# Final result written back into the x1 buffer and stored from there, and the first two attention steps taken out of the hardware loops

A Trainium2 kernel in raw Bass, reviewed for correctness before it was run.

## The reference

~~~python
import numpy as np
import jax
import jax.numpy as jnp
def _softmax(x, axis=-1):
    return jax.nn.softmax(x, axis=axis)
def _gelu(x):
    return jax.nn.gelu(x, approximate=True)
def _silu(x):
    return jax.nn.silu(x)
def _sigmoid(x):
    return jax.nn.sigmoid(x)
def _layernorm(x, axis=-1, eps=1e-05):
    m = jnp.mean(x, axis=axis, keepdims=True)
    v = jnp.var(x, axis=axis, keepdims=True)
    return (x - m) / jnp.sqrt(v + eps)
def _scatter_add(tgt, idx, src, axis=0):
    return tgt.at[idx].add(src)
def _segment_sum(src, seg, n):
    return jax.ops.segment_sum(src, seg, n)
kernel_name = 'mk_cond_seq_d1_seqx_r8_8a38e0'
def setup_inputs(seed: int=0):
    np.random.seed(seed)
    _w = jnp.asarray
    def _rec_inputs():
        import jax
        import jax.numpy as jnp
        _rk = jax.random.key(seed)
        x = 7.22e-05 + 1 * jax.random.normal(jax.random.fold_in(_rk, 1), (128, 32, 128), jnp.float32)
        _lenS = 32 - jax.random.randint(jax.random.fold_in(_rk, 7), (128,), 0, max(1, 32 // 4) + 1, jnp.int32)
        _lenS2 = 32 - jax.random.randint(jax.random.fold_in(_rk, 8), (128,), 0, max(1, 32 // 4) + 1, jnp.int32)
        cond_1024 = 0.0061147 + 1.02565 * jax.random.normal(jax.random.fold_in(_rk, 11), (128, 128), jnp.float32)
        return (x, cond_1024)
    x, cond_1024 = _rec_inputs()
    def _L0_cond_setup():
        import jax, jax.numpy as jnp
        import numpy as np
        B, L, D, NH, MLP = (4, 256, 128, 16, 512)
        KD = D // NH
        EPS = 1e-05
        def layer_norm(x, scale=None):
            mu = jnp.mean(x, axis=-1, keepdims=True)
            var = jnp.var(x, axis=-1, keepdims=True)
            y = (x - mu) * jax.lax.rsqrt(var + EPS)
            return y * scale if scale is not None else y
        def rotary_pos_emb(x):
            dim, seq = (x.shape[-1], x.shape[-2])
            inv_freqs = 10000.0 ** (-jnp.arange(0, dim, 2, dtype=jnp.float32) / dim)
            grid = jnp.arange(seq, dtype=jnp.float32)[:, None] * inv_freqs[None, :]
            sin = jnp.repeat(jnp.sin(grid), 2, axis=-1)
            cos = jnp.repeat(jnp.cos(grid), 2, axis=-1)
            x1, x2 = (x[..., ::2], x[..., 1::2])
            xs = jnp.stack([-x2, x1], axis=-1).reshape(x.shape)
            return x * cos + xs * sin
        key = jax.random.key(seed)
        ks = jax.random.split(key, 11)
        def lin(k, fan_in, fan_out):
            return jax.random.normal(k, (fan_in, fan_out), jnp.float32) / np.sqrt(fan_in)
        return {'x': jax.random.normal(ks[0], (B, L, D), jnp.float32), 't_emb': jax.random.normal(ks[1], (B, 1, D), jnp.float32), 'w_scale': lin(ks[2], D, D), 'w_offset': lin(ks[3], D, D), 'wq': lin(ks[4], D, D), 'wk': lin(ks[5], D, D), 'wv': lin(ks[6], D, D), 'wo': lin(ks[7], D, D), 'mlp_ln_scale': jnp.ones((D,), jnp.float32), 'w1': lin(ks[8], D, MLP), 'w2': lin(ks[9], MLP, D)}
    _L0_cond_all = _L0_cond_setup()
    _L0_cond_in = {k: v for k, v in _L0_cond_all.items() if k in ('w_scale', 'w_offset', 'wq', 'wk', 'wv', 'wo', 'mlp_ln_scale', 'w1', 'w2')}
    del _L0_cond_all
    return {'x': x, 'cond_1024': cond_1024, 'L0_cond_w_scale': _L0_cond_in['w_scale'], 'L0_cond_w_offset': _L0_cond_in['w_offset'], 'L0_cond_wq': _L0_cond_in['wq'], 'L0_cond_wk': _L0_cond_in['wk'], 'L0_cond_wv': _L0_cond_in['wv'], 'L0_cond_wo': _L0_cond_in['wo'], 'L0_cond_mlp_ln_scale': _L0_cond_in['mlp_ln_scale'], 'L0_cond_w1': _L0_cond_in['w1'], 'L0_cond_w2': _L0_cond_in['w2']}
def reference(x, cond_1024, L0_cond_w_scale, L0_cond_w_offset, L0_cond_wq, L0_cond_wk, L0_cond_wv, L0_cond_wo, L0_cond_mlp_ln_scale, L0_cond_w1, L0_cond_w2):
    import jax
    import jax.numpy as jnp
    def _L0_cond_ref(x, t_emb, w_scale, w_offset, wq, wk, wv, wo, mlp_ln_scale, w1, w2):
        import jax, jax.numpy as jnp
        import numpy as np
        B, L, D, NH, MLP = (4, 256, 128, 16, 512)
        KD = D // NH
        EPS = 1e-05
        def layer_norm(x, scale=None):
            mu = jnp.mean(x, axis=-1, keepdims=True)
            var = jnp.var(x, axis=-1, keepdims=True)
            y = (x - mu) * jax.lax.rsqrt(var + EPS)
            return y * scale if scale is not None else y
        def rotary_pos_emb(x):
            dim, seq = (x.shape[-1], x.shape[-2])
            inv_freqs = 10000.0 ** (-jnp.arange(0, dim, 2, dtype=jnp.float32) / dim)
            grid = jnp.arange(seq, dtype=jnp.float32)[:, None] * inv_freqs[None, :]
            sin = jnp.repeat(jnp.sin(grid), 2, axis=-1)
            cos = jnp.repeat(jnp.cos(grid), 2, axis=-1)
            x1, x2 = (x[..., ::2], x[..., 1::2])
            xs = jnp.stack([-x2, x1], axis=-1).reshape(x.shape)
            return x * cos + xs * sin
        b, l, d = x.shape
        scale = t_emb @ w_scale
        offset = t_emb @ w_offset
        h = layer_norm(x) * scale + offset
        q = h @ wq / jnp.sqrt(jnp.asarray(d, h.dtype))
        q = q.reshape(b, l, NH, KD).transpose(0, 2, 1, 3)
        k = (h @ wk).reshape(b, l, NH, KD).transpose(0, 2, 1, 3)
        v = (h @ wv).reshape(b, l, NH, KD).transpose(0, 2, 1, 3)
        q = rotary_pos_emb(q)
        k = rotary_pos_emb(k)
        logits = jnp.einsum('bhik,bhjk->bhij', q, k)
        a = jax.nn.softmax(logits, axis=-1)
        y = jnp.einsum('bhij,bhjv->bhiv', a, v)
        y = y.transpose(0, 2, 1, 3).reshape(b, l, d)
        x = x + y @ wo
        h2 = layer_norm(x, mlp_ln_scale)
        h2 = jax.nn.gelu(h2 @ w1) @ w2
        return x + h2
    x = _L0_cond_ref(x, cond_1024[:, None, :], L0_cond_w_scale, L0_cond_w_offset, L0_cond_wq, L0_cond_wk, L0_cond_wv, L0_cond_wo, L0_cond_mlp_ln_scale, L0_cond_w1, L0_cond_w2)
    return x
_drawn_inputs = setup_inputs
def setup_inputs(seed=0):
    import zlib
    import numpy as np
    out = dict(_drawn_inputs(seed))
    spreads = {'L0_cond_mlp_ln_scale': (1.0, 0.2)}
    factors = {}
    for name, (base, spread) in spreads.items():
        noise = np.random.default_rng([zlib.crc32(name.encode()), seed]).standard_normal(out[name].shape)
        drawn = base * np.exp(spread * noise) if base else spread * noise
        out[name] = jnp.asarray(drawn.astype(out[name].dtype))
    for name, factor in factors.items():
        out[name] = (out[name] * factor).astype(out[name].dtype)
    return out
~~~

## The kernel before

This version passed the check below.

~~~python
from contextlib import ExitStack
import numpy as np
import concourse.bass as bass
from concourse import mybir
F32 = mybir.dt.float32
ALU = mybir.AluOpType
ACT = mybir.ActivationFunctionType
AX_X = mybir.AxisListType.X
P = 128
BATCH, SEQ, DIM = 128, 32, 128
HEADS = 16
HEAD_DIM = DIM // HEADS
HALF = HEAD_DIM // 2
HIDDEN = 512
CHUNKS = HIDDEN // P
EPS = 1e-5
TILE_BATCHES = P // SEQ
TILES = BATCH * SEQ // P
ST = 4
STEPS = TILES // ST
ST_TOKENS = ST * P
ST_BATCHES = ST * TILE_BATCHES
V_COLS = HEAD_DIM + 1
V_BLOCK = HEADS * V_COLS
ACT_HEADS = 7
def build(nc, x, cond, w_scale, w_offset, wqk, wv, wo, ln_scale, w1, w2, rope, head_mask, identity, out):
    ctx = ExitStack()
    with ctx:
        def sb(name, shape):
            return ctx.enter_context(nc.sbuf_tensor(name, shape, F32))
        def pb(name, cols):
            return ctx.enter_context(nc.psum_tensor(name, [P, cols], F32))
        def sem(name):
            return ctx.enter_context(nc.semaphore(name))
        x_sb = sb("x_sb", [P, TILES, DIM])
        x1_sb = sb("x1_sb", [P, TILES, DIM])
        cond_sb = sb("cond_sb", [P, DIM])
        wsc_sb = sb("wsc_sb", [P, DIM])
        wof_sb = sb("wof_sb", [P, DIM])
        wqk_sb = sb("wqk_sb", [P, 2 * DIM])
        wv_sb = sb("wv_sb", [P, DIM])
        wo_sb = sb("wo_sb", [P, DIM])
        lns_sb = sb("lns_sb", [P, 1])
        w1_sb = sb("w1_sb", [P, HIDDEN])
        w1s_sb = sb("w1s_sb", [P, HIDDEN])
        w2_sb = sb("w2_sb", [P, CHUNKS, DIM])
        rope_sb = sb("rope_sb", [P, 2, HEAD_DIM])
        mask_sb = sb("mask_sb", [P, HEADS])
        ident = sb("ident", [P, P])
        condT = sb("condT", [P, BATCH])
        scaleT = sb("scaleT", [P, BATCH])
        offT = sb("offT", [P, BATCH])
        eps_sb = sb("eps_sb", [P, ST])
        half_neg = sb("half_neg", [P, ST])
        stats = [sb(f"stats{u}", [P, ST, 6]) for u in range(2)]
        mv = [sb(f"mv{u}", [P, ST, 2]) for u in range(2)]
        veps = [sb(f"veps{u}", [P, ST]) for u in range(2)]
        rstd = [sb(f"rstd{u}", [P, ST]) for u in range(2)]
        xn = sb("xn", [P, ST, DIM])
        hs = sb("hs", [P, ST_TOKENS])
        hT = [sb(f"hT{u}", [P, ST_TOKENS]) for u in range(2)]
        rope_a = sb("rope_a", [P, ST * 2 * DIM])
        rope_b = sb("rope_b", [P, ST * 2 * DIM])
        qk_rot = sb("qk_rot", [P, ST * 2 * DIM])
        qT = [sb(f"qT{u}", [P, ST_TOKENS]) for u in range(2)]
        kT = sb("kT", [P, ST_TOKENS])
        k_spread = [sb(f"k_spread{u}", [P, HEADS, ST_TOKENS]) for u in range(2)]
        v_diag = [sb(f"v_diag{u}", [P, ST, TILE_BATCHES, HEADS, V_COLS]) for u in range(2)]
        neg_max = [sb(f"neg_max{u}", [P, HEADS]) for u in range(2)]
        shifted = [sb(f"shifted{u}", [P, HEADS * SEQ]) for u in range(2)]
        expd = [sb(f"expd{u}", [P, HEADS * SEQ]) for u in range(2)]
        eT = [sb(f"eT{u}", [P, HEADS * SEQ]) for u in range(2)]
        recip = sb("recip", [P, ST * HEADS])
        y_sb = sb("y_sb", [P, ST_TOKENS])
        yT = sb("yT", [P, ST_TOKENS])
        gelu = [sb(f"gelu{u}", [P, CHUNKS, ST_TOKENS]) for u in range(2)]
        out_sb = [sb(f"out_sb{u}", [P, ST, DIM]) for u in range(2)]
        bank_t = pb("bank_t", 512)
        bank_v = pb("bank_v", 512)
        bank_qk = pb("bank_qk", 1024)
        bank_log = [pb(f"bank_log{u}", 512) for u in range(2)]
        bank_pv = [pb(f"bank_pv{u}", 512) for u in range(2)]
        hidden_bank = [bank_qk[:, 0:512], bank_qk[:, 512:1024], bank_log[0][:, :], bank_log[1][:, :]]
        s_x_first = sem("x_first")
        s_x_rest = sem("x_rest")
        s_setup = sem("setup_loaded")
        s_attn_w = sem("attn_weights_loaded")
        s_mlp_w = sem("mlp_weights_loaded")
        s_half = sem("exponent_set")
        s_vzero = sem("v_diag_zeroed")
        s_vones = sem("v_diag_ones")
        s_condT_ps = sem("condT_in_psum")
        s_condT = sem("condT_ready")
        s_mod_ps = sem("modulation_in_psum")
        s_mod = sem("modulation_ready")
        s_w1s = sem("w1_scaled")
        s_stats = sem("stats_done")
        s_mv = sem("mean_var_done")
        s_veps = sem("var_eps_done")
        s_rstd = sem("rstd_ready")
        s_xn = sem("normed_ready")
        s_xnT = sem("normedT_in_psum")
        s_hs = sem("scaled_ready")
        s_hT = sem("hT_ready")
        s_qk = sem("qk_in_psum")
        s_v = sem("v_in_psum")
        s_rope = sem("rope_products_ready")
        s_rot = sem("qk_rotated")
        s_qkT = sem("qkT_in_psum")
        s_qT = sem("qT_ready")
        s_kT = sem("kT_ready")
        s_spread_a = sem("k_spread_by_act")
        s_spread_p = sem("k_spread_by_pool")
        s_vd = sem("v_diag_ready")
        s_log = sem("logits_in_psum")
        s_max = sem("max_done")
        s_shift = sem("logits_shifted")
        s_exp = sem("exp_done")
        s_eT = sem("expT_ready")
        s_pv = sem("pv_in_psum")
        s_recip = sem("recip_done")
        s_y = sem("y_normalised")
        s_yT = sem("yT_ready")
        s_wo = sem("proj_in_psum")
        s_x1 = sem("x1_ready")
        b_stats = sem("mlp_stats_done")
        b_mv = sem("mlp_mean_var_done")
        b_veps = sem("mlp_var_eps_done")
        b_rstd = sem("mlp_rstd_ready")
        b_n = sem("mlp_normed_ready")
        b_nT_ps = sem("mlp_normedT_in_psum")
        b_nT = sem("mlp_normedT_ready")
        b_h = sem("hidden_in_psum")
        b_g = sem("gelu_ready")
        b_o = sem("mlp_out_in_psum")
        b_res = sem("result_ready")
        b_store = [sem(f"result_stored{u}") for u in range(2)]
        x_t = x.rearrange("(t b) l d -> (b l) t d", b=TILE_BATCHES)
        out_t = out.rearrange("(t b) l d -> (b l) t d", b=TILE_BATCHES)
        block = ctx.enter_context(nc.Block())
        @block.sync
        def _(sp):
            sp.dma_start(x_sb[:, 0:ST, :], x_t[:, 0:ST, :]).then_inc(s_x_first, 16)
            sp.dma_start(ident[:, :], identity).then_inc(s_setup, 16)
            sp.dma_start(cond_sb[:, :], cond).then_inc(s_setup, 16)
            sp.dma_start(wsc_sb[:, :], w_scale).then_inc(s_setup, 16)
            sp.dma_start(wof_sb[:, :], w_offset).then_inc(s_setup, 16)
            sp.dma_start(wqk_sb[:, :], wqk).then_inc(s_attn_w, 16)
            sp.dma_start(wv_sb[:, :], wv).then_inc(s_attn_w, 16)
            sp.dma_start(rope_sb[:, :, :], rope).then_inc(s_attn_w, 16)
            sp.dma_start(mask_sb[:, :], head_mask).then_inc(s_attn_w, 16)
            sp.dma_start(wo_sb[:, :], wo).then_inc(s_attn_w, 16)
            sp.dma_start(x_sb[:, ST:TILES, :], x_t[:, ST:TILES, :]).then_inc(s_x_rest, 16)
            sp.dma_start(w1_sb[:, :], w1).then_inc(s_mlp_w, 16)
            sp.dma_start(lns_sb[:, :], ln_scale).then_inc(s_mlp_w, 16)
            sp.dma_start(w2_sb[:, :, :], w2.rearrange("(c p) n -> p c n", p=P)).then_inc(s_mlp_w, 16)
            with sp.Fori(0, STEPS // 2) as i:
                for u in range(2):
                    g = 2 * i + u
                    sp.wait_ge(b_res, g + 1)
                    sp.dma_start(out_t[:, bass.ds(ST * g, ST), :], out_sb[u][:, :, :]).then_inc(b_store[u], 16)
            for u in range(2):
                sp.wait_ge(b_store[u], 16 * (STEPS // 2))
        @block.vector
        def _(dve):
            def norm_stats(src, m, u, stats_sem):
                for t in range(ST):
                    last = nc.vector.bn_stats(stats[u][:, t, :], src[:, ST * m + t, :])
                last.then_inc(stats_sem, 1)
            def norm_aggregate(u, mv_sem):
                for t in range(ST):
                    last = nc.vector.bn_aggr(mv[u][:, t, :], stats[u][:, t, :])
                last.then_inc(mv_sem, 1)
            def normalise(m, u):
                dve.wait_ge(s_rstd, m + 1)
                dve.wait_ge(s_xnT, m)
                for t in range(ST):
                    last = nc.vector.tensor_scalar(xn[:, t, :], x_sb[:, ST * m + t, :], mv[u][:, t, 0:1],
                                                   rstd[u][:, t:t + 1], ALU.subtract, ALU.mult)
                last.then_inc(s_xn, 1)
            def modulate(m):
                dve.wait_ge(s_xnT, m + 1)
                dve.wait_ge(s_hT, m)
                nc.vector.tensor_tensor(
                    hs[:, :].rearrange("p (b l) -> p b l", l=SEQ),
                    bank_t[:, :].rearrange("p (b l) -> p b l", l=SEQ),
                    scaleT[:, bass.ds(ST_BATCHES * m, ST_BATCHES)].unsqueeze(2).to_broadcast([P, ST_BATCHES, SEQ]),
                    ALU.mult).then_inc(s_hs, 1)
            def rotate(m):
                n = ST * 2 * HEADS
                src = bank_qk[:, :].rearrange("p (n d) -> p n d", d=HEAD_DIM)
                a = rope_a[:, :].rearrange("p (n d) -> p n d", d=HEAD_DIM)
                b = rope_b[:, :].rearrange("p (n d) -> p n d", d=HEAD_DIM)
                dve.wait_ge(s_qk, m + 1)
                dve.wait_ge(s_rot, m)
                nc.vector.tensor_tensor(a, src, rope_sb[:, 0:1, :].to_broadcast([P, n, HEAD_DIM]), ALU.mult)
                nc.vector.tensor_tensor(b[:, :, 0:HALF], src[:, :, HALF:HEAD_DIM],
                                        rope_sb[:, 1:2, 0:HALF].to_broadcast([P, n, HALF]), ALU.mult)
                nc.vector.tensor_tensor(b[:, :, HALF:HEAD_DIM], src[:, :, 0:HALF],
                                        rope_sb[:, 1:2, HALF:HEAD_DIM].to_broadcast([P, n, HALF]),
                                        ALU.mult).then_inc(s_rope, 1)
            def shift(m, t, aggregate_m=None, aggregate_u=None):
                src = bank_log[t % 2][:, :].rearrange("p (h k) -> p h k", k=SEQ)
                if aggregate_m is not None:
                    dve.wait_ge(s_stats, aggregate_m + 1)
                dve.wait_ge(s_log, ST * m + t + 1)
                nc.vector.tensor_reduce(neg_max[t % 2][:, :], src, axis=AX_X, op=ALU.max,
                                        negate=True).then_inc(s_max, 1)
                if aggregate_m is not None:
                    norm_aggregate(aggregate_u, s_mv)
                if t >= 2:
                    dve.wait_ge(s_exp, ST * m + t - 1)
                else:
                    dve.wait_ge(s_exp, ST * m)
                dve.wait_ge(s_max, ST * m + t + 1)
                nc.vector.tensor_tensor(shifted[t % 2][:, :].rearrange("p (h k) -> p h k", k=SEQ), src,
                                        neg_max[t % 2][:, :].unsqueeze(2).to_broadcast([P, HEADS, SEQ]),
                                        ALU.add).then_inc(s_shift, 1)
            def transpose_exp(m, t):
                dve.wait_ge(s_exp, ST * m + t + 1)
                if t >= 2:
                    dve.wait_ge(s_pv, ST * m + t - 1)
                else:
                    dve.wait_ge(s_pv, ST * m)
                nc.vector.transpose(eT[t % 2][:, :], expd[t % 2][:, :]).then_inc(s_eT, 1)
            def divide(m, pair):
                n = 2 * TILE_BATCHES * 4
                src = bank_pv[pair][:, 0:n * V_COLS].rearrange("p (n c) -> p n c", c=V_COLS)
                rec = recip[:, n * pair:n * (pair + 1)]
                dve.wait_ge(s_pv, ST * m + 2 * pair + 2)
                nc.vector.reciprocal(rec.unsqueeze(2), src[:, :, HEAD_DIM:V_COLS]).then_inc(s_recip, 1)
                dve.wait_ge(s_recip, 2 * m + pair + 1)
                nc.vector.tensor_tensor(
                    y_sb[:, 2 * P * pair:2 * P * (pair + 1)].rearrange("p (n d) -> p n d", d=HEAD_DIM),
                    src[:, :, 0:HEAD_DIM], rec.unsqueeze(2).to_broadcast([P, n, HEAD_DIM]),
                    ALU.mult).then_inc(s_y, 1)
            def transpose_y(m):
                dve.wait_ge(s_y, 2 * m + 2)
                dve.wait_ge(s_wo, m)
                nc.vector.transpose(yT[:, :], y_sb[:, :]).then_inc(s_yT, 1)
            def residual(m):
                dve.wait_ge(s_wo, m + 1)
                nc.vector.tensor_tensor(x1_sb[:, bass.ds(ST * m, ST), :],
                                        bank_t[:, :].rearrange("p (t d) -> p t d", d=DIM),
                                        x_sb[:, bass.ds(ST * m, ST), :], ALU.add).then_inc(s_x1, 1)
            def body(m, u, ahead1, ahead2):
                if ahead2:
                    norm_stats(x_sb, m + 2, u, s_stats)
                    shift(m, 0, m + 2, u)
                    normalise(m + 2, u)
                else:
                    shift(m, 0)
                shift(m, 1)
                transpose_exp(m, 0)
                shift(m, 2)
                transpose_exp(m, 1)
                if ahead2:
                    modulate(m + 2)
                shift(m, 3)
                transpose_exp(m, 2)
                divide(m, 0)
                transpose_exp(m, 3)
                divide(m, 1)
                transpose_y(m)
                if ahead2:
                    rotate(m + 2)
                residual(m)
            nc.vector.memset(eps_sb[:, :], EPS).then_inc(s_half, 1)
            nc.vector.memset(half_neg[:, :], -0.5).then_inc(s_half, 1)
            for u in range(2):
                nc.vector.memset(v_diag[u][:, :, :, :, :], 0.0).then_inc(s_vzero, 1)
            dve.wait_ge(s_x_first, 16)
            norm_stats(x_sb, 0, 0, s_stats)
            dve.wait_ge(s_stats, 1)
            norm_aggregate(0, s_mv)
            dve.wait_ge(s_vzero, 2)
            for u in range(2):
                for b in range(TILE_BATCHES):
                    last = nc.vector.memset(
                        v_diag[u][SEQ * b:SEQ * (b + 1), :, b, :, HEAD_DIM:V_COLS], 1.0)
            last.then_inc(s_vones, 1)
            dve.wait_ge(s_condT_ps, 1)
            nc.vector.tensor_copy(condT[:, :], bank_pv[0][:, 0:BATCH]).then_inc(s_condT, 1)
            normalise(0, 0)
            dve.wait_ge(s_mod_ps, 2)
            nc.vector.tensor_copy(scaleT[:, :], bank_pv[0][:, 0:BATCH]).then_inc(s_mod, 1)
            nc.vector.tensor_copy(offT[:, :], bank_pv[0][:, BATCH:2 * BATCH]).then_inc(s_mod, 1)
            dve.wait_ge(s_mod, 2)
            modulate(0)
            dve.wait_ge(s_x_rest, 16)
            norm_stats(x_sb, 1, 1, s_stats)
            dve.wait_ge(s_stats, 2)
            norm_aggregate(1, s_mv)
            dve.wait_ge(s_attn_w, 80)
            rotate(0)
            normalise(1, 1)
            modulate(1)
            rotate(1)
            with dve.Fori(0, STEPS // 2 - 1) as i:
                for u in range(2):
                    body(2 * i + u, u, True, True)
            body(STEPS - 2, 0, True, False)
            body(STEPS - 1, 1, False, False)
            def mlp_normalise(g, u):
                dve.wait_ge(b_rstd, g + 1)
                dve.wait_ge(b_nT_ps, g)
                for t in range(ST):
                    last = nc.vector.tensor_scalar(xn[:, t, :], x1_sb[:, ST * g + t, :], mv[u][:, t, 0:1],
                                                   rstd[u][:, t:t + 1], ALU.subtract, ALU.mult)
                last.then_inc(b_n, 1)
            def mlp_norm(g, u):
                norm_stats(x1_sb, g, u, b_stats)
                dve.wait_ge(b_stats, g + 1)
                norm_aggregate(u, b_mv)
                mlp_normalise(g, u)
            def mlp_residual(g, u, reuse):
                dve.wait_ge(b_o, g + 1)
                if reuse is not None:
                    dve.wait_ge(b_store[u], reuse)
                nc.vector.tensor_tensor(out_sb[u][:, :, :], bank_pv[u][:, :].rearrange("p (t d) -> p t d", d=DIM),
                                        x1_sb[:, bass.ds(ST * g, ST), :], ALU.add).then_inc(b_res, 1)
            dve.wait_ge(s_mlp_w, 48)
            nc.vector.tensor_scalar(w1s_sb[:, :], w1_sb[:, :], lns_sb[:, 0:1], None, ALU.mult).then_inc(s_w1s, 1)
            dve.wait_ge(s_x1, STEPS)
            for g in range(3):
                mlp_norm(g, g % 2)
            with dve.Fori(0, STEPS // 2 - 2) as i:
                for u in range(2):
                    g = 2 * i + u
                    norm_stats(x1_sb, g + 3, 1 - u, b_stats)
                    dve.wait_ge(b_stats, g + 4)
                    mlp_residual(g, u, 16 * i)
                    norm_aggregate(1 - u, b_mv)
                    mlp_normalise(g + 3, 1 - u)
            mlp_norm(STEPS - 1, 1)
            for g in range(STEPS - 4, STEPS):
                mlp_residual(g, g % 2, 16 * (g // 2))
        @block.gpsimd
        def _(pool):
            def inv_sigma(m, u, mv_sem, veps_sem, rstd_sem):
                pool.wait_ge(mv_sem, m + 1)
                nc.gpsimd.tensor_tensor(veps[u][:, :].unsqueeze(2), mv[u][:, :, 1:2], eps_sb[:, :].unsqueeze(2),
                                        ALU.add).then_inc(veps_sem, 1)
                pool.wait_ge(veps_sem, m + 1)
                nc.gpsimd.tensor_tensor(rstd[u][:, :], veps[u][:, :], half_neg[:, :], ALU.pow).then_inc(rstd_sem, 1)
            def add_offset(m, u, reuse):
                pool.wait_ge(s_hs, m + 1)
                if reuse:
                    pool.wait_ge(s_v, m - 1)
                nc.gpsimd.tensor_tensor(
                    hT[u][:, :].rearrange("p (b l) -> p b l", l=SEQ),
                    hs[:, :].rearrange("p (b l) -> p b l", l=SEQ),
                    offT[:, bass.ds(ST_BATCHES * m, ST_BATCHES)].unsqueeze(2).to_broadcast([P, ST_BATCHES, SEQ]),
                    ALU.add).then_inc(s_hT, 1)
            def rotate_add(m):
                pool.wait_ge(s_rope, m + 1)
                pool.wait_ge(s_qkT, m)
                nc.gpsimd.tensor_tensor(qk_rot[:, :], rope_a[:, :], rope_b[:, :], ALU.add).then_inc(s_rot, 1)
            def spread(m, u, first, last_head, reuse):
                if first == ACT_HEADS:
                    pool.wait_ge(s_kT, m + 1)
                    if reuse:
                        pool.wait_ge(s_log, ST * (m - 1))
                    last = nc.gpsimd.tensor_tensor(k_spread[u][:, first, :], kT[:, :],
                                                   mask_sb[:, first:first + 1].to_broadcast([P, ST_TOKENS]), ALU.mult)
                    first += 1
                for h in range(first, last_head):
                    last = nc.gpsimd.tensor_scalar(k_spread[u][:, h, :], kT[:, :], mask_sb[:, h:h + 1], 0.0,
                                                   ALU.mult, ALU.add)
                if last_head == HEADS:
                    last.then_inc(s_spread_p, 1)
            mid = (ACT_HEADS + HEADS) // 2
            pool.wait_ge(s_half, 2)
            inv_sigma(0, 0, s_mv, s_veps, s_rstd)
            pool.wait_ge(s_mod, 2)
            add_offset(0, 0, False)
            inv_sigma(1, 1, s_mv, s_veps, s_rstd)
            rotate_add(0)
            add_offset(1, 1, False)
            pool.wait_ge(s_attn_w, 80)
            spread(0, 0, ACT_HEADS, HEADS, False)
            with pool.Fori(0, STEPS // 2 - 1) as i:
                for u in range(2):
                    m = 2 * i + u
                    rotate_add(m + 1)
                    inv_sigma(m + 2, u, s_mv, s_veps, s_rstd)
                    spread(m + 1, 1 - u, ACT_HEADS, mid, True)
                    add_offset(m + 2, u, True)
                    spread(m + 1, 1 - u, mid, HEADS, True)
            rotate_add(STEPS - 1)
            spread(STEPS - 1, 1, ACT_HEADS, HEADS, True)
            with pool.Fori(0, STEPS // 2) as i:
                for u in range(2):
                    inv_sigma(2 * i + u, u, b_mv, b_veps, b_rstd)
        @block.scalar
        def _(act):
            def place_v(m, u, reuse):
                act.wait_ge(s_v, m + 1)
                if reuse:
                    act.wait_ge(s_pv, ST * (m - 1))
                for b in range(TILE_BATCHES):
                    rows = slice(SEQ * b, SEQ * (b + 1))
                    last = nc.scalar.activation(
                        v_diag[u][rows, :, b, :, 0:HEAD_DIM],
                        bank_v[rows, :].rearrange("p (t h d) -> p t h d", h=HEADS, d=HEAD_DIM), ACT.Copy)
                last.then_inc(s_vd, 1)
            def evict_qkT(m, u, reuse):
                act.wait_ge(s_qkT, m + 1)
                if reuse:
                    act.wait_ge(s_log, ST * (m - 1))
                nc.scalar.activation(qT[u][:, :], bank_qk[:, 0:512], ACT.Copy,
                                     scale=float(DIM) ** -0.5).then_inc(s_qT, 1)
                act.wait_ge(s_spread_p, m)
                act.wait_ge(s_spread_a, m)
                nc.scalar.activation(kT[:, :], bank_qk[:, 512:1024], ACT.Copy).then_inc(s_kT, 1)
            def spread(m, u, first, last_head):
                if first == 0:
                    act.wait_ge(s_kT, m + 1)
                for h in range(first, last_head):
                    last = nc.scalar.activation(k_spread[u][:, h, :], kT[:, :], ACT.Copy,
                                                scale=mask_sb[:, h:h + 1])
                if last_head == ACT_HEADS:
                    last.then_inc(s_spread_a, 1)
            def exponentiate(m, t):
                act.wait_ge(s_shift, ST * m + t + 1)
                if t >= 2:
                    act.wait_ge(s_eT, ST * m + t - 1)
                else:
                    act.wait_ge(s_eT, ST * m)
                nc.scalar.activation(expd[t % 2][:, :], shifted[t % 2][:, :], ACT.Exp).then_inc(s_exp, 1)
            mid = ACT_HEADS // 2
            act.wait_ge(s_vones, 1)
            place_v(0, 0, False)
            act.wait_ge(s_attn_w, 80)
            evict_qkT(0, 0, False)
            spread(0, 0, 0, ACT_HEADS)
            with act.Fori(0, STEPS // 2 - 1) as i:
                for u in range(2):
                    m = 2 * i + u
                    exponentiate(m, 0)
                    place_v(m + 1, 1 - u, True)
                    exponentiate(m, 1)
                    evict_qkT(m + 1, 1 - u, True)
                    spread(m + 1, 1 - u, 0, mid)
                    exponentiate(m, 2)
                    spread(m + 1, 1 - u, mid, ACT_HEADS)
                    exponentiate(m, 3)
            m = STEPS - 2
            exponentiate(m, 0)
            place_v(m + 1, 1, True)
            exponentiate(m, 1)
            evict_qkT(m + 1, 1, True)
            spread(m + 1, 1, 0, mid)
            exponentiate(m, 2)
            spread(m + 1, 1, mid, ACT_HEADS)
            exponentiate(m, 3)
            for t in range(ST):
                exponentiate(STEPS - 1, t)
            def evict_nT(g):
                act.wait_ge(b_nT_ps, g + 1)
                act.wait_ge(b_h, CHUNKS * g)
                nc.scalar.activation(hT[0][:, :], bank_t[:, :], ACT.Copy).then_inc(b_nT, 1)
            def gelus(g, u, reuse):
                for c in range(CHUNKS):
                    act.wait_ge(b_h, CHUNKS * g + c + 1)
                    if reuse and c == 0:
                        act.wait_ge(b_o, g - 1)
                    nc.scalar.activation(gelu[u][:, c, :], hidden_bank[c], ACT.Gelu_apprx_tanh).then_inc(b_g, 1)
            act.wait_ge(s_v, STEPS)
            evict_nT(0)
            gelus(0, 0, False)
            evict_nT(1)
            gelus(1, 1, False)
            with act.Fori(1, STEPS // 2) as i:
                for u in range(2):
                    evict_nT(2 * i + u)
                    gelus(2 * i + u, u, True)
        @block.tensor
        def _(pe):
            def transpose_norm(m, reuse):
                pe.wait_ge(s_xn, m + 1)
                pe.wait_ge(s_hs, m)
                if reuse:
                    pe.wait_ge(s_x1, m - 2)
                for t in range(ST):
                    last = nc.tensor.transpose(bank_t[:, P * t:P * (t + 1)], xn[:, t, :], ident[:, :])
                last.then_inc(s_xnT, 1)
            def project(m, u):
                pe.wait_ge(s_hT, m + 1)
                pe.wait_ge(s_kT, m)
                pe.wait_ge(s_qT, m)
                for t in range(ST):
                    last = nc.tensor.matmul(bank_qk[:, 2 * DIM * t:2 * DIM * (t + 1)], hT[u][:, P * t:P * (t + 1)],
                                            wqk_sb[:, :], start=True, stop=True)
                last.then_inc(s_qk, 1)
                pe.wait_ge(s_vd, m)
                for t in range(ST):
                    last = nc.tensor.matmul(bank_v[:, DIM * t:DIM * (t + 1)], hT[u][:, P * t:P * (t + 1)],
                                            wv_sb[:, :], start=True, stop=True)
                last.then_inc(s_v, 1)
            def transpose_qk(m):
                pe.wait_ge(s_rot, m + 1)
                for j in range(2):
                    for t in range(ST):
                        c = 2 * DIM * t + DIM * j
                        last = nc.tensor.transpose(bank_qk[:, 512 * j + P * t:512 * j + P * (t + 1)],
                                                   qk_rot[:, c:c + DIM], ident[:, :])
                last.then_inc(s_qkT, 1)
            def logits(m, u, t):
                if t == 0:
                    pe.wait_ge(s_qT, m + 1)
                    pe.wait_ge(s_spread_a, m + 1)
                    pe.wait_ge(s_spread_p, m + 1)
                if t >= 2:
                    pe.wait_ge(s_shift, ST * m + t - 1)
                else:
                    pe.wait_ge(s_shift, ST * m)
                for b in range(TILE_BATCHES):
                    c = P * t + SEQ * b
                    last = nc.tensor.matmul(bank_log[t % 2][SEQ * b:SEQ * (b + 1), :], qT[u][:, c:c + SEQ],
                                            k_spread[u][:, :, c:c + SEQ], start=True, stop=True)
                last.then_inc(s_log, 1)
            def weigh(m, u, t):
                if t == 0:
                    pe.wait_ge(s_vd, m + 1)
                    pe.wait_ge(s_y, 2 * m)
                pe.wait_ge(s_eT, ST * m + t + 1)
                for g in range(4):
                    for j in range(4):
                        h = 4 * j + g
                        base = (t % 2) * TILE_BATCHES * 4 * V_COLS
                        dst = bank_pv[t // 2][SEQ * j:SEQ * (j + 1), base:base + TILE_BATCHES * 4 * V_COLS]
                        dst = dst.rearrange("p (b g c) -> p b g c", b=TILE_BATCHES, g=4)[:, :, g, :]
                        last = nc.tensor.matmul(dst, eT[t % 2][:, SEQ * h:SEQ * (h + 1)],
                                                v_diag[u][:, t, :, h, :], start=True, stop=True)
                last.then_inc(s_pv, 1)
            def project_out(m, ahead2):
                pe.wait_ge(s_yT, m + 1)
                if ahead2:
                    pe.wait_ge(s_hs, m + 3)
                else:
                    pe.wait_ge(s_x1, m)
                for t in range(ST):
                    last = nc.tensor.matmul(bank_t[:, DIM * t:DIM * (t + 1)], yT[:, P * t:P * (t + 1)],
                                            wo_sb[:, :], start=True, stop=True)
                last.then_inc(s_wo, 1)
            def body(m, u, ahead1, ahead2):
                logits(m, u, 0)
                logits(m, u, 1)
                if ahead1:
                    transpose_qk(m + 1)
                weigh(m, u, 0)
                logits(m, u, 2)
                if ahead2:
                    transpose_norm(m + 2, True)
                weigh(m, u, 1)
                logits(m, u, 3)
                weigh(m, u, 2)
                weigh(m, u, 3)
                if ahead2:
                    project(m + 2, u)
                project_out(m, ahead2)
            pe.wait_ge(s_setup, 64)
            nc.tensor.transpose(bank_pv[0][:, 0:BATCH], cond_sb[:, :], ident[:, :]).then_inc(s_condT_ps, 1)
            pe.wait_ge(s_condT, 1)
            nc.tensor.matmul(bank_pv[0][:, 0:BATCH], wsc_sb[:, :], condT[:, :], start=True,
                             stop=True).then_inc(s_mod_ps, 1)
            nc.tensor.matmul(bank_pv[0][:, BATCH:2 * BATCH], wof_sb[:, :], condT[:, :], start=True,
                             stop=True).then_inc(s_mod_ps, 1)
            transpose_norm(0, False)
            pe.wait_ge(s_attn_w, 80)
            project(0, 0)
            transpose_norm(1, False)
            transpose_qk(0)
            project(1, 1)
            with pe.Fori(0, STEPS // 2 - 1) as i:
                for u in range(2):
                    body(2 * i + u, u, True, True)
            body(STEPS - 2, 0, True, False)
            body(STEPS - 1, 1, False, False)
            def transpose_mlp_norm(g):
                pe.wait_ge(b_n, g + 1)
                pe.wait_ge(b_nT, g)
                for t in range(ST):
                    last = nc.tensor.transpose(bank_t[:, P * t:P * (t + 1)], xn[:, t, :], ident[:, :])
                last.then_inc(b_nT_ps, 1)
            def hidden(g):
                pe.wait_ge(b_nT, g + 1)
                for c in range(CHUNKS):
                    pe.wait_ge(b_g, CHUNKS * g)
                    nc.tensor.matmul(hidden_bank[c], w1s_sb[:, P * c:P * (c + 1)], hT[0][:, :], start=True,
                                     stop=True).then_inc(b_h, 1)
            def down(g, u, reuse):
                pe.wait_ge(b_g, CHUNKS * (g + 1))
                if reuse:
                    pe.wait_ge(b_res, g - 1)
                for t in range(ST):
                    for c in range(CHUNKS):
                        last = nc.tensor.matmul(bank_pv[u][:, DIM * t:DIM * (t + 1)],
                                                gelu[u][:, c, P * t:P * (t + 1)], w2_sb[:, c, :],
                                                start=(c == 0), stop=(c == CHUNKS - 1))
                last.then_inc(b_o, 1)
            pe.wait_ge(s_mlp_w, 48)
            pe.wait_ge(s_w1s, 1)
            transpose_mlp_norm(0)
            hidden(0)
            transpose_mlp_norm(1)
            for g in range(2):
                hidden(g + 1)
                transpose_mlp_norm(g + 2)
                down(g, g, False)
            with pe.Fori(1, STEPS // 2 - 1) as i:
                for u in range(2):
                    g = 2 * i + u
                    hidden(g + 1)
                    transpose_mlp_norm(g + 2)
                    down(g, u, True)
            hidden(STEPS - 1)
            down(STEPS - 2, 0, True)
            down(STEPS - 1, 1, True)
def _constants():
    freq = 10000.0 ** (-np.arange(0, HEAD_DIM, 2, dtype=np.float32) / HEAD_DIM)
    grid = (np.arange(P, dtype=np.float32) % SEQ)[:, None] * freq[None, :].astype(np.float32)
    cos, sin = np.cos(grid).astype(np.float32), np.sin(grid).astype(np.float32)
    rope = np.stack([np.concatenate([cos, cos], 1), np.concatenate([-sin, sin], 1)], 1)
    mask = (np.arange(P)[:, None] // HEAD_DIM == np.arange(HEADS)[None, :]).astype(np.float32)
    return np.ascontiguousarray(rope, np.float32), mask, np.eye(P, dtype=np.float32)
def kernel(**inputs):
    import concourse.bacc as bacc
    from concourse.bass_utils import run_bass_kernel_spmd as run
    pre = "L0_cond_"
    order = np.concatenate([h * HEAD_DIM + np.concatenate([np.arange(0, HEAD_DIM, 2), np.arange(1, HEAD_DIM, 2)])
                            for h in range(HEADS)])
    wq, wk = (np.asarray(inputs[pre + n])[:, order] for n in ("wq", "wk"))
    rope, mask, eye = _constants()
    arrays = {
        "x_in": np.asarray(inputs["x"]),
        "cond_in": np.asarray(inputs["cond_1024"]),
        "w_scale_in": np.asarray(inputs[pre + "w_scale"]),
        "w_offset_in": np.asarray(inputs[pre + "w_offset"]),
        "wqk_in": np.concatenate([wq, wk], 1),
        "wv_in": np.asarray(inputs[pre + "wv"]),
        "wo_in": np.asarray(inputs[pre + "wo"]),
        "ln_scale_in": np.asarray(inputs[pre + "mlp_ln_scale"]).reshape(DIM, 1),
        "w1_in": np.asarray(inputs[pre + "w1"]),
        "w2_in": np.asarray(inputs[pre + "w2"]),
        "rope_in": rope,
        "head_mask_in": mask,
        "identity_in": eye,
    }
    arrays = {n: np.ascontiguousarray(a) for n, a in arrays.items()}
    nc = bacc.Bacc("TRN2", target_bir_lowering=False, num_devices=1)
    args = [nc.dram_tensor(n, a.shape, mybir.dt.from_np(a.dtype), kind="ExternalInput").ap() for n, a in arrays.items()]
    out = nc.dram_tensor("block_out", (BATCH, SEQ, DIM), F32, kind="ExternalOutput").ap()
    build(nc, *args, out)
    r = run(nc, [arrays], core_ids=[0])
    return r.results[0]["block_out"]
~~~

## The change

The MLP residual now adds its result in place into `x1_sb`, and the stores read that buffer. The two `out_sb` buffers and the vector engine's wait for buffer reuse go away, and one semaphore counts all eight stores. The first two attention steps are unrolled on the vector, gpsimd, scalar and tensor engines, so their indices and wait values are constants and the first step omits reuse waits that have nothing to wait for. The gpsimd and scalar loop bodies become helper functions shared by the unrolled and looped steps.

~~~diff
--- before.py
+++ after.py
@@ -73,9 +73,8 @@
         recip = sb("recip", [P, ST * HEADS])
         y_sb = sb("y_sb", [P, ST_TOKENS])
         yT = sb("yT", [P, ST_TOKENS])
         gelu = [sb(f"gelu{u}", [P, CHUNKS, ST_TOKENS]) for u in range(2)]
-        out_sb = [sb(f"out_sb{u}", [P, ST, DIM]) for u in range(2)]
         bank_t = pb("bank_t", 512)
         bank_v = pb("bank_v", 512)
         bank_qk = pb("bank_qk", 1024)
         bank_log = [pb(f"bank_log{u}", 512) for u in range(2)]
@@ -133,9 +132,9 @@
         b_h = sem("hidden_in_psum")
         b_g = sem("gelu_ready")
         b_o = sem("mlp_out_in_psum")
         b_res = sem("result_ready")
-        b_store = [sem(f"result_stored{u}") for u in range(2)]
+        s_store = sem("result_stored")
         x_t = x.rearrange("(t b) l d -> (b l) t d", b=TILE_BATCHES)
         out_t = out.rearrange("(t b) l d -> (b l) t d", b=TILE_BATCHES)
         block = ctx.enter_context(nc.Block())
         @block.sync
@@ -153,15 +152,13 @@
             sp.dma_start(x_sb[:, ST:TILES, :], x_t[:, ST:TILES, :]).then_inc(s_x_rest, 16)
             sp.dma_start(w1_sb[:, :], w1).then_inc(s_mlp_w, 16)
             sp.dma_start(lns_sb[:, :], ln_scale).then_inc(s_mlp_w, 16)
             sp.dma_start(w2_sb[:, :, :], w2.rearrange("(c p) n -> p c n", p=P)).then_inc(s_mlp_w, 16)
-            with sp.Fori(0, STEPS // 2) as i:
-                for u in range(2):
-                    g = 2 * i + u
-                    sp.wait_ge(b_res, g + 1)
-                    sp.dma_start(out_t[:, bass.ds(ST * g, ST), :], out_sb[u][:, :, :]).then_inc(b_store[u], 16)
-            for u in range(2):
-                sp.wait_ge(b_store[u], 16 * (STEPS // 2))
+            with sp.Fori(0, STEPS) as g:
+                sp.wait_ge(b_res, g + 1)
+                sp.dma_start(out_t[:, bass.ds(ST * g, ST), :],
+                             x1_sb[:, bass.ds(ST * g, ST), :]).then_inc(s_store, 16)
+            sp.wait_ge(s_store, 16 * STEPS)
         @block.vector
         def _(dve):
             def norm_stats(src, m, u, stats_sem):
                 for t in range(ST):
@@ -295,9 +292,11 @@
             rotate(0)
             normalise(1, 1)
             modulate(1)
             rotate(1)
-            with dve.Fori(0, STEPS // 2 - 1) as i:
+            for m in range(2):
+                body(m, m, True, True)
+            with dve.Fori(1, STEPS // 2 - 1) as i:
                 for u in range(2):
                     body(2 * i + u, u, True, True)
             body(STEPS - 2, 0, True, False)
             body(STEPS - 1, 1, False, False)
@@ -312,13 +311,11 @@
                 norm_stats(x1_sb, g, u, b_stats)
                 dve.wait_ge(b_stats, g + 1)
                 norm_aggregate(u, b_mv)
                 mlp_normalise(g, u)
-            def mlp_residual(g, u, reuse):
+            def mlp_residual(g, u):
                 dve.wait_ge(b_o, g + 1)
-                if reuse is not None:
-                    dve.wait_ge(b_store[u], reuse)
-                nc.vector.tensor_tensor(out_sb[u][:, :, :], bank_pv[u][:, :].rearrange("p (t d) -> p t d", d=DIM),
+                nc.vector.tensor_tensor(x1_sb[:, bass.ds(ST * g, ST), :], bank_pv[u][:, :].rearrange("p (t d) -> p t d", d=DIM),
                                         x1_sb[:, bass.ds(ST * g, ST), :], ALU.add).then_inc(b_res, 1)
             dve.wait_ge(s_mlp_w, 48)
             nc.vector.tensor_scalar(w1s_sb[:, :], w1_sb[:, :], lns_sb[:, 0:1], None, ALU.mult).then_inc(s_w1s, 1)
             dve.wait_ge(s_x1, STEPS)
@@ -328,14 +325,14 @@
                 for u in range(2):
                     g = 2 * i + u
                     norm_stats(x1_sb, g + 3, 1 - u, b_stats)
                     dve.wait_ge(b_stats, g + 4)
-                    mlp_residual(g, u, 16 * i)
+                    mlp_residual(g, u)
                     norm_aggregate(1 - u, b_mv)
                     mlp_normalise(g + 3, 1 - u)
             mlp_norm(STEPS - 1, 1)
             for g in range(STEPS - 4, STEPS):
-                mlp_residual(g, g % 2, 16 * (g // 2))
+                mlp_residual(g, g % 2)
         @block.gpsimd
         def _(pool):
             def inv_sigma(m, u, mv_sem, veps_sem, rstd_sem):
                 pool.wait_ge(mv_sem, m + 1)
@@ -378,16 +375,19 @@
             rotate_add(0)
             add_offset(1, 1, False)
             pool.wait_ge(s_attn_w, 80)
             spread(0, 0, ACT_HEADS, HEADS, False)
-            with pool.Fori(0, STEPS // 2 - 1) as i:
-                for u in range(2):
-                    m = 2 * i + u
-                    rotate_add(m + 1)
-                    inv_sigma(m + 2, u, s_mv, s_veps, s_rstd)
-                    spread(m + 1, 1 - u, ACT_HEADS, mid, True)
-                    add_offset(m + 2, u, True)
-                    spread(m + 1, 1 - u, mid, HEADS, True)
+            def body(m, u, reuse):
+                rotate_add(m + 1)
+                inv_sigma(m + 2, u, s_mv, s_veps, s_rstd)
+                spread(m + 1, 1 - u, ACT_HEADS, mid, reuse)
+                add_offset(m + 2, u, True)
+                spread(m + 1, 1 - u, mid, HEADS, reuse)
+            for m in range(2):
+                body(m, m, m > 0)
+            with pool.Fori(1, STEPS // 2 - 1) as i:
+                for u in range(2):
+                    body(2 * i + u, u, True)
             rotate_add(STEPS - 1)
             spread(STEPS - 1, 1, ACT_HEADS, HEADS, True)
             with pool.Fori(0, STEPS // 2) as i:
                 for u in range(2):
@@ -433,28 +433,23 @@
             place_v(0, 0, False)
             act.wait_ge(s_attn_w, 80)
             evict_qkT(0, 0, False)
             spread(0, 0, 0, ACT_HEADS)
-            with act.Fori(0, STEPS // 2 - 1) as i:
-                for u in range(2):
-                    m = 2 * i + u
-                    exponentiate(m, 0)
-                    place_v(m + 1, 1 - u, True)
-                    exponentiate(m, 1)
-                    evict_qkT(m + 1, 1 - u, True)
-                    spread(m + 1, 1 - u, 0, mid)
-                    exponentiate(m, 2)
-                    spread(m + 1, 1 - u, mid, ACT_HEADS)
-                    exponentiate(m, 3)
-            m = STEPS - 2
-            exponentiate(m, 0)
-            place_v(m + 1, 1, True)
-            exponentiate(m, 1)
-            evict_qkT(m + 1, 1, True)
-            spread(m + 1, 1, 0, mid)
-            exponentiate(m, 2)
-            spread(m + 1, 1, mid, ACT_HEADS)
-            exponentiate(m, 3)
+            def body(m, u, reuse):
+                exponentiate(m, 0)
+                place_v(m + 1, 1 - u, reuse)
+                exponentiate(m, 1)
+                evict_qkT(m + 1, 1 - u, reuse)
+                spread(m + 1, 1 - u, 0, mid)
+                exponentiate(m, 2)
+                spread(m + 1, 1 - u, mid, ACT_HEADS)
+                exponentiate(m, 3)
+            for m in range(2):
+                body(m, m, m > 0)
+            with act.Fori(1, STEPS // 2 - 1) as i:
+                for u in range(2):
+                    body(2 * i + u, u, True)
+            body(STEPS - 2, 0, True)
             for t in range(ST):
                 exponentiate(STEPS - 1, t)
             def evict_nT(g):
                 act.wait_ge(b_nT_ps, g + 1)
@@ -572,9 +567,11 @@
             project(0, 0)
             transpose_norm(1, False)
             transpose_qk(0)
             project(1, 1)
-            with pe.Fori(0, STEPS // 2 - 1) as i:
+            for m in range(2):
+                body(m, m, True, True)
+            with pe.Fori(1, STEPS // 2 - 1) as i:
                 for u in range(2):
                     body(2 * i + u, u, True, True)
             body(STEPS - 2, 0, True, False)
             body(STEPS - 1, 1, False, False)
~~~

## The check

The check is the build for the chip, then a run in the instruction-level simulator with its race detector on. The run must end, and the outputs must be finite and agree with the reference within bounds. The ways it can end:

A. it passes
B. a data race: two accesses to the same memory (SBUF, PSUM or DRAM) that nothing orders, a PSUM bank conflict among them
C. a semaphore race: a wait that different increments can meet, or an increment or clear that is not ordered with a wait and can change what the wait sees
D. deadlock or hang: instructions wait on each other for ever, whether the build finds the cycle, the simulator stops, or the run times out
E. NaN or inf turns up in an output or on the way
F. wrong values: finite, but they differ from the reference by more than the check allows
G. a read of memory that was never written or still holds another tile's data, or an access out of bounds
H. the build refuses the kernel: no space, an operand or instruction that the hardware rules do not allow, or a check of the builder such as low-precision accumulation
I. the chip stops the program with an error

## The review, before the run

**In-place `x1_sb`.** `mlp_residual(g)` reads and writes `x1_sb[:, bass.ds(ST * g, ST), :]`.
- The two access patterns are identical, so each element is read before it is replaced. The other input is PSUM, so at most one tensor input comes from PSUM, as before.
- Earlier writer: the attention `residual(g)`, closed by `dve.wait_ge(s_x1, STEPS)`.
- Earlier readers: `norm_stats(x1_sb, g, ...)` is followed by `dve.wait_ge(b_stats, g + 1)`. `mlp_normalise(g)` raises `b_n`, then comes the chain `b_nT_ps`, `b_nT`, `b_h`, `b_g`, `b_o`, and the residual waits `b_o >= g + 1`. No old value is still needed.
- In the loop, statistics run for g+3 while the residual overwrites g. These are different 2 KiB ranges per partition.

**Stores.** SP waits `b_res >= g + 1` and reads slice g.
- `b_res` rises once per residual, in order: 4 in the loop (trips i=0,1) and 4 in the tail, 8 in all.
- No later instruction writes slice g, so removing the `b_store` waits leaves no reuse hazard.
- A store of g may overlap the residual of g+1, but their byte ranges are disjoint. The DRAM slices are disjoint too.

**`s_store`.** Eight DMAs add 16 each, and the only wait is for `16 * STEPS` = 128. Several stores may be in flight, but only the full total meets that wait. No intermediate value is used. `s_attn_w` uses the same pattern (5 DMAs, wait 80).

**Did the removed waits order anything else?**
- `mv[1-u]` is rewritten for g+3 after its use at g+1. The vector engine has already passed `b_rstd >= g + 2`, so gpsimd has read it.
- `xn` is guarded by `b_nT_ps`.
- `bank_pv[u]` is guarded by `b_res` in `down`.

**Peeling.** TILES = 32 and STEPS = 8. Each engine runs m=0,1 in Python, then `Fori(1, 3)` gives m=2..5, then the tail runs 6 and 7. Gpsimd runs bodies 0..5, then `rotate_add(7)` and `spread(7, ...)`. Scalar runs bodies 0..5, `body(STEPS - 2, 0, True)`, then the exponentials of step 7. Each step occurs once, with u = m mod 2.

**Dropped reuse waits at m=0.**
- `place_v(1, 1, False)` drops `s_pv >= 0`. `evict_qkT(1, 1, False)` and gpsimd `spread(1, 1, ...)` drop `s_log >= 0`. All were vacuous.
- At m=1 reuse is True, with thresholds of 4.
- `v_diag[1]` memsets are still covered by `s_vones`. `kT` reuse still has `s_spread_p` and `s_spread_a` waits.
- `add_offset(2, 0, True)` still waits `s_v >= 1`.
- Literal zero waits such as `s_x1 >= 0` match existing ones, for example `s_xnT >= 0` in `normalise(0, 0)`.

**Scope and names.** `mid` is set before both new `body` helpers. No use of `out_sb` or `b_store` remains. Freed SBUF only relaxes space, and PSUM stays at eight banks.

**Numerics.** The same sum goes to a different address. The store reads x1 plus the MLP output with the same layout as `out_t`.

**Least trusted place.** It is the store inside `sp.Fori(0, STEPS)`. Formerly only its DRAM side had a runtime offset; now `x1_sb[:, bass.ds(ST * g, ST), :]` also makes the SBUF source register-addressed. Partitions still come from dim 0, and the offset `ST*g*DIM` stays within the row (at most 28 of 32 tiles, plus 4). The Trainium skill's DMA page gives the SBUF base an entry in the DGE table, so such an address has a form. A race detector that took the whole tensor for a dynamic slice would report store g against residual g+1. The earlier version's neighbouring dynamic `out_t` stores were not ordered against each other by any wait and passed, which argues against so coarse a check.

Chances: A 91%, B 3%, C 1%, D 1%, E 0.5%, F 1%, G 0.5%, H 1.5%, I 0.5%.
Forecast: A

## The result

The version passed the check.

## Which parts matter

Each of these was run through the same check:

- the change without its part at lines 77 to 77 (from `out_sb = [sb(f"out_sb{u}", [P, ST, DIM]) for u in range(2)]`) of the kernel before: passed the check

## Why

**In-place result.** `mlp_residual(g)` now writes the slice it reads, `x1_sb[:, bass.ds(ST * g, ST), :]`, with the same pattern on input and output. It is safe because every earlier use of that slice is closed.
- The attention write is closed by `dve.wait_ge(s_x1, STEPS)`.
- The statistics read is closed by the wait on `b_stats` that follows each `norm_stats(x1_sb, ...)`.
- The normalising read lies on the path that yields the residual's own input: `b_n`, `b_nT_ps`, `b_nT`, `b_h`, `b_g`, then `dve.wait_ge(b_o, g + 1)`.

Inside the loop, which runs two trips with g = 0 to 3, the look-ahead statistics read slice g + 3, and the residual, which comes after the wait on `b_stats`, writes slice g. A residual that wrote a slice still awaiting normalisation would feed a finished output into the layer norm and give finite, wrong values (not run).

**Store against residual.** SP waits `sp.wait_ge(b_res, g + 1)`. `b_res` rises once per residual, four times in the loop and four in the tail. After its residual nothing writes slice g again, so the vector engine no longer needs to wait for a store. A wait of `g` instead of `g + 1` would let the store read a slice while the vector engine writes it (not run).

Nothing orders store g against residual g + 1; only their disjoint ranges separate them. The check accepted this, although the SBUF source offset of the store is held in a register.

**One semaphore for eight stores.** Eight increments of 16 make 128, and the only wait is `sp.wait_ge(s_store, 16 * STEPS)`. The Trainium skill's page "DMA: Bandwidth & Descriptors" says that a partial count on a semaphore shared by DMAs in flight does not show which data has landed. Here only the full total is used. If the vector engine still needed a reuse wait at a partial value of `s_store`, later stores could help meet it (not run). Writing in place removes the need for such a wait.

**Peeling.** STEPS is 8. Each attention engine runs `for m in range(2)`, then a loop from 1 to 3, which gives m = 2 to 5, then the tail. Every step occurs once, with u equal to m mod 2. A loop still starting at 0 on one engine would repeat steps 0 and 1 there against thresholds already passed (not run).

**Dropped waits.** At m = 0 the helpers get `reuse` false, which removes `s_pv >= 0` in `place_v` and `s_log >= 0` in `evict_qkT` and gpsimd's `spread`. Each was met from the start. At m = 1 `reuse` is true and the thresholds are 4.

Even those thresholds are backed by tensor engine order. `place_v(2, 0, ...)` also waits for `s_v` at 3, raised by `project(2, 0)`, which stands after all four `weigh` calls of step 0. Likewise `s_qkT` at 3 comes after all `logits` of step 0.

**What the runs show.** The kernel before, the change, and the change with the line allocating `out_sb` left in all passed. The last shows that freeing that memory is not what makes the change pass.

The evidence does not settle whether each remaining part would pass alone. It also does not settle how finely the detector resolves slices with register offsets, beyond its not reporting these.

## On a chip

A simulator pass leaves open how close the chip's `Exp` and `Gelu_apprx_tanh` come to the reference: the Trainium skill's page "ScalarE: Activation LUTs" reports measured exp errors of up to 165 ULP, and nothing shown measures this kernel. Whether the removed vector waits save time on a chip rests on nothing shown.

## The review in hindsight

The forecast of A was right. The step that decided it was the section on `x1_sb`: the review listed the earlier writer, both earlier readers and the later store of a slice, and named the wait or chain that closes each. With "No later instruction writes slice g" it showed why the `b_store` waits could go. Counting the peeled trips and the zero thresholds closed the other half of the change.

It named the register-addressed store source as least trusted and kept 3% for a data race, with a detector that treats a dynamic slice as the whole tensor as the case it described. No such report came. Its supporting argument came from the old neighbouring `out_t` stores, which were not ordered against each other by any wait and passed.

One thing it left out: the reuse waits kept at m = 1 are also implied by tensor engine order through `s_v` and `s_qkT`. That would have shown that the peeled waits had a margin, but the verdict does not depend on it.

## What to carry to other kernels

When a staging buffer is removed by writing a result over its own input, list every earlier reader and writer of that slice and find the wait that closes each, then check that nothing writes the slice after its store is released. When several DMAs in flight share one semaphore, check that each wait is for the full total; a reuse wait at a partial value can be met by later DMAs' increments unless something holds those DMAs back or each buffer in flight has its own semaphore. When trips are peeled off a loop that runs on several engines, count the steps on each engine and put numbers into every threshold, since a wait for zero can be dropped and a wait for four needs something to stand in its place.
